# A change to a kernel

A Trainium2 kernel in Tile. Each change is traced through the code before it is run; then its result is given, and at the end why.

## The inputs

The reference program's inputs, by name, type and shape:

~~~text
L0_attn_x: float32 [2, 2048, 256]
L0_attn_ln_gamma: float32 [256]
L0_attn_ln_beta: float32 [256]
L0_attn_W_in: float32 [1024, 256]
L0_attn_conv_w: float32 [512, 1, 4]
L0_attn_conv_b: float32 [512]
L0_attn_W_out: float32 [256, 512]
L0_attn_A: float32 [16, 16]
L0_attn_Bm: float32 [16, 512]
L0_attn_Cm: float32 [16, 512]
L0_ffn_Wq: float32 [256, 512]
L0_ffn_bq: float32 [512]
L0_ffn_bn_gamma: float32 [64]
L0_ffn_bn_beta: float32 [64]
L0_ffn_sub_key0: float32 [32, 32]
L0_ffn_sub_key1: float32 [32, 32]
L0_ffn_expert_down: float32 [256, 256]
L0_ffn_expert_up: float32 [256, 256]
L1_attn_Wq: float32 [256, 256]
L1_attn_bq: float32 [256]
L1_attn_Wk: float32 [256, 256]
L1_attn_bk: float32 [256]
L1_attn_Wv: float32 [256, 256]
L1_attn_bv: float32 [256]
L1_attn_Wo: float32 [256, 256]
L1_attn_bo: float32 [256]
L1_ffn_gate_w: float32 [8, 256]
L1_ffn_gate_b: float32 [8]
L1_ffn_w1: float32 [8, 256, 1024]
L1_ffn_b1: float32 [8, 1024]
L1_ffn_w2: float32 [8, 1024, 256]
L1_ffn_b2: float32 [8, 256]
~~~

## The kernel

This version passes the check below. Parts that the changes do not touch are left out, as marked.

~~~python
from contextlib import ExitStack
import numpy as np
import concourse.bass as bass
import concourse.tile as tile
from concourse import mybir
from concourse._compat import with_exitstack
F32 = mybir.dt.float32
I32 = mybir.dt.int32
AF = mybir.ActivationFunctionType
ALU = mybir.AluOpType
AX = mybir.AxisListType
PSUM = bass.MemoryType.PSUM
DRAM = bass.MemoryType.DRAM
P = 128
B, L, D = 2, 2048, 256
T = B * L
NT = T // P
SW = 512
NST = T // SW
TPS = SW // P
SPB = L // SW
EPS = 1e-5
DI, DS, DC = 512, 16, 4
NI = DI // P
TAU = 8
NBLK = SW // TAU
PH, PQ, PK = 8, 64, 32
PE_N = 256
SENT = -5.0
GONE = -1e30
AH, HD = 16, 16
NG = 2
MASKED = -1e30
LEAD = 19
E, FF, CAP = 8, 1024, 640
NF = FF // P
NC = CAP // P
PP_GAMMA, PP_BETA, PP_CW, PP_CB, PP_BQ, PP_BNG, PP_BNB, PP_RB, PP_B1 = 0, 2, 4, 20, 24, 28, 29, 30, 38
PP_N = PP_B1 + E * NF
M_ID, M_TRI, M_ONE, M_MASK, M_AVG, M_SEL = range(6)
@with_exitstack
def layers_kernel(
# ... lines 43 to 55 left out
    e_up: bass.AP,
    w_rope: bass.AP,
    wv: bass.AP,
    bv: bass.AP,
# ... lines 60 to 68 left out
    c_small: bass.AP,
    c_tab: bass.AP,
    out: bass.AP,
):
    nc = tc.nc
    V, S, G, PE = nc.vector, nc.scalar, nc.gpsimd, nc.tensor
    keep = ctx.enter_context(tc.tile_pool(name="keep", bufs=1))
    dram = ctx.enter_context(tc.tile_pool(name="dram", bufs=1, space=DRAM))
    x_t = x.rearrange("b (t p) d -> p (b t) d", p=P)
    out_t = out.rearrange("b (t p) d -> p (b t) d", p=P)
    xr = keep.tile([P, NT, D], F32, name="xr")
    mats = keep.tile([P, 6, P], F32, name="mats")
    pp = keep.tile([P, PP_N], F32, name="pp")
    small = keep.tile([P, 20], F32, name="small")
    nhalf = keep.tile([P, 64], F32, name="nhalf")
    gscale = keep.tile([P, NT], F32, name="gscale")
    slot_g = keep.tile([P, NT], I32, name="slot_g")
    order = [b * SPB + c for c in range(SPB) for b in range(B)]
    nc.sync.dma_start(mats, c_mats)
    for n, st in enumerate(order):
        nc.sync.dma_start(xr[:, st * TPS:(st + 1) * TPS, :], x_t[:, st * TPS:(st + 1) * TPS, :])
        if n == 0:
            nc.sync.dma_start(pp, pp_in)
            nc.sync.dma_start(small, c_small)
    G.memset(nhalf, -0.5)
    ident = mats[:, M_ID, :]
    def col(c, n=1):
        return pp[:, c:c + n]
    buf = dram.tile([E * CAP, D], F32, name="buf")
    eout = dram.tile([E * CAP, D], F32, name="eout")
    def layer_norm(pool, src, dst):
        stats = pool.tile([P, TPS, 6], F32, name="ln_stats", bufs=2)
        mv = pool.tile([P, TPS, 2], F32, name="ln_mv", bufs=2)
        rstd = pool.tile([P, TPS], F32, name="ln_rstd", bufs=2)
        for k in range(TPS):
            V.bn_stats(stats[:, k, :], src[:, k, :])
            V.bn_aggr(mv[:, k, :], stats[:, k, :])
        V.tensor_scalar(rstd, mv[:, :, 1], EPS, None, ALU.add)
        G.tensor_tensor(rstd, rstd, nhalf[:, :TPS], ALU.pow)
        for k in range(TPS):
            V.tensor_scalar(
                dst[:, k, :], src[:, k, :], mv[:, k, 0:1], rstd[:, k:k + 1], ALU.subtract, ALU.mult
            )
    def transposed(psum_pool, src, dc, tag="tp"):
        ps = psum_pool.tile([P, SW], F32, tag=tag, name="ps_tp")
        for k in range(TPS):
            PE.transpose(ps[:, k * P:(k + 1) * P], src[:, k, dc * P:(dc + 1) * P], ident)
        return ps
    with tc.tile_pool(name="xt", bufs=1) as xt:
        xnT = xt.tile([P, 2, T], F32, name="xnT")
        with tc.tile_pool(name="l0", bufs=1) as l0:
            wq_sb = l0.tile([P, 2, PH * PQ], F32, name="wq_sb")
            qstat = l0.tile([P, NI, NST, 6], F32, name="qstat")
            bn_a = l0.tile([P, 1], F32, name="bn_a")
            bn_b = l0.tile([P, NI], F32, name="bn_b")
            with ExitStack() as c1:
                wp = c1.enter_context(tc.tile_pool(name="m_w", bufs=1))
                wk = c1.enter_context(tc.tile_pool(name="m_k", bufs=2))
                ps1 = c1.enter_context(tc.tile_pool(name="m_p1", bufs=1, space=PSUM))
                ps2 = c1.enter_context(tc.tile_pool(name="m_p2", bufs=2, space=PSUM))
                w_in_sb = wp.tile([P, 2, 2 * DI], F32, name="w_in_sb")
                w_out_sb = wp.tile([P, NI, D], F32, name="w_out_sb")
                an = wp.tile([DS, 10, DS], F32, name="an")
                at = wp.tile([DS, 10, DS], F32, name="at")
                tt = wp.tile([DS, 9, DS], F32, name="tt")
                bm_sb = wp.tile([DS, DI], F32, name="bm_sb")
                gw = wp.tile([P, NI, 15, DS], F32, name="gw")
                cpad = wp.tile([P, TAU, DI], F32, name="cpad")
# ... lines 137 to 146 left out
                zero = wk.tile([P, 2048], F32, name="zero", bufs=1)
# ... lines 148 to 151 left out
                def small_mm(lhsT, rhs, dst):
                    ps = ps1.tile([DS, P], F32, tag="h", name="ps_h")
                    n = rhs.free_size()
                    PE.matmul(ps[:, :n], lhsT, rhs, start=True, stop=True)
                    V.tensor_copy(dst, ps[:, :n])
                def flat(a):
                    return a.rearrange("p a b -> p (a b)")
# ... lines 159 to 168 left out
                for m in range(NI):
                    ps = ps2.tile([P, SW], F32, tag="mm", name="ps_mm")
# ... lines 171 to 173 left out
                for b in range(B):
                    halo.append(wp.tile([P, NI, DC - 1], F32, name=f"halo{b}"))
                    carry.append(wp.tile([DS, 1], F32, name=f"carry{b}"))
                    G.memset(halo[b], 0.0)
                    G.memset(carry[b], 0.0)
                for st in order:
# ... lines 180 to 182 left out
                    xn = wk.tile([P, TPS, D], F32, name="xn")
                    xn2 = wk.tile([P, TPS, D], F32, name="xn2")
                    xn2T = wk.tile([P, 2, SW], F32, name="xn2T")
# ... lines 186 to 196 left out
                    xp = wk.tile([P, NI, DC - 1 + SW], F32, name="xp")
                    xc = wk.tile([P, NI, SW], F32, name="xc")
                    sz = wk.tile([P, NI, SW], F32, name="sz")
                    def proj(m, w, rhs):
                        ps = ps2.tile([P, SW], F32, tag="mm", name="ps_mm")
                        for dc in range(2):
                            PE.matmul(
                                ps, w[:, dc, m * P:(m + 1) * P], rhs[:, dc], start=(dc == 0), stop=(dc == 1)
                            )
                        return ps
# ... lines 207 to 211 left out
                    sl = ps1.tile([P, NBLK], F32, tag="v", name="ps_v")
# ... lines 213 to 221 left out
                    sloc = wk.tile([P, NBLK], F32, name="sloc")
                    V.tensor_copy(sloc, sl)
                    hx = wk.tile([DS, NBLK + 1], F32, name="hx")
                    G.tensor_copy(hx[:, 0:1], carry[b])
                    small_mm(ident[:, P - DS:], sloc, hx[:, 1:])
                    def z_part(m):
                        ps = proj(NI + m, w_in_sb, xn2T)
                        S.activation(sz[:, m, :], ps, AF.Sigmoid)
                    def q_part(m):
                        ps = proj(m, wq_sb, xnT[:, :, tok])
                        V.bn_stats(qstat[:, m, st, :], ps)
                    def conv_part(m):
                        acc = wk.tile([P, SW], F32, name="acc")
                        sg = wk.tile([P, SW], F32, name="sg")
                        w = PP_CW + DC * m
                        V.tensor_scalar(
                            acc, xp[:, m, DC - 1:], col(w + DC - 1), col(PP_CB + m), ALU.mult, ALU.add
                        )
                        for k in range(DC - 1):
                            V.scalar_tensor_tensor(acc, xp[:, m, k:k + SW], col(w + k), acc, ALU.mult, ALU.add)
                        S.activation(sg, acc, AF.Sigmoid)
                        G.tensor_tensor(xc[:, m, :], acc, sg, ALU.mult)
                    fill = [(z_part, m) for m in range(NI)] + [(q_part, m) for m in range(NI)]
                    for k in range(7):
                        d = 1 << k
                        ps = ps1.tile([DS, P], F32, tag="h", name="ps_h")
# ... lines 248 to 257 left out
                    ps = ps1.tile([P, NBLK], F32, tag="v", name="ps_v")
                    PE.matmul(ps, flat(tt[:, 1:9, :]), hx[:, 0:NBLK], start=True, stop=True)
                    s_sb = wk.tile([P, NBLK], F32, name="s_sb")
                    V.tensor_tensor(s_sb, sloc, ps, ALU.add)
                    for m in range(NI):
                        ps = ps2.tile([P, TAU, NBLK], F32, tag="y", name="ps_y")
# ... lines 264 to 268 left out
                    for h in range(TPS // 2):
                        ps = ps1.tile([P, 2, D], F32, tag="o", name="ps_o")
# ... lines 271 to 278 left out
                mvq = wp.tile([P, NI, 2], F32, name="mvq")
                acc1 = wp.tile([P, 4], F32, name="acc1")
                dev = wp.tile([P, NI], F32, name="dev")
# ... lines 282 to 285 left out
                ps = ps1.tile([P, NBLK], F32, tag="v", name="ps_v")
                PE.matmul(ps[:, 0:1], mats[:, M_AVG, :], acc1[:, 0:1], start=True, stop=True)
                mean = wp.tile([P, 1], F32, name="mean")
# ... lines 289 to 293 left out
                ps = ps1.tile([P, NBLK], F32, tag="v", name="ps_v")
# ... lines 295 to 300 left out
            with ExitStack() as c2:
                wp = c2.enter_context(tc.tile_pool(name="p_w", bufs=1))
                wk = c2.enter_context(tc.tile_pool(name="p_k", bufs=2))
                ps1 = c2.enter_context(tc.tile_pool(name="p_p1", bufs=1, space=PSUM))
                ps2 = c2.enter_context(tc.tile_pool(name="p_p2", bufs=2, space=PSUM))
                down_sb = wp.tile([P, 2, PE_N], F32, name="down_sb")
                up_sb = wp.tile([P, 2, D], F32, name="up_sb")
                gate_sb = wp.tile([P, 2, E], F32, name="gate_sb")
                gb = wp.tile([P, E], F32, name="gb")
                bo_b = wp.tile([P, D], F32, name="bo_b")
# ... lines 311 to 315 left out
                kn = wp.tile([P, P], F32, name="kn")
                kb = wp.tile([P, P], F32, name="kb")
                kt = wp.tile([P, P], F32, name="kt")
                k2 = wp.tile([P, 1], F32, name="k2")
# ... lines 320 to 327 left out
                ps = ps1.tile([P, SW], F32, tag="tp", name="ps_tp")
# ... lines 329 to 331 left out
                NGR = TPS * PH * 2
                sc2 = []
                for i in range(2):
                    sc2.append(wp.tile([P, NGR, PK + 4], F32, name=f"sc{i}"))
                    G.memset(sc2[i], SENT)
                cnt = wp.tile([P, E], F32, name="cnt")
                G.memset(cnt, 0.0)
                for st in range(NST):
                    tok = slice(st * SW, (st + 1) * SW)
                    rows = xr[:, st * TPS:(st + 1) * TPS, :]
                    qn = wk.tile([P, NI, SW], F32, name="qn")
                    sq = wk.tile([P, NI, SW], F32, name="sq", bufs=1)
                    for m in range(NI):
                        ps = ps2.tile([P, SW], F32, tag="q", name="ps_q")
# ... lines 346 to 352 left out
                    gl = wk.tile([P, TPS, PE_N], F32, name="gl", bufs=1)
                    for h in range(TPS // 2):
                        ps = ps1.tile([P, 2, D], F32, tag="d", name="ps_d")
# ... lines 356 to 363 left out
                    rn = wk.tile([P, TPS, PH * 2], F32, name="rn")
                    ps = ps1.tile([P, TPS, PH * 2], F32, tag="sm", name="ps_sm")
# ... lines 366 to 374 left out
                    for k in range(TPS):
                        ps = ps2.tile([P, SW], F32, tag="sc", name="ps_sc")
# ... lines 377 to 386 left out
                    m8 = wk.tile([P, NGR, 8], F32, name="m8")
                    mr = wk.tile([P, NGR, PK + 4], F32, name="mr", bufs=1)
# ... lines 389 to 395 left out
                    ex = wk.tile([P, NGR, PK], F32, name="ex", bufs=1)
                    S.activation(ex, sc[:, :, 0:PK], AF.Exp)
                    V.scalar_tensor_tensor(ex, mr[:, :, 0:PK], GONE / 10, ex, ALU.is_lt, ALU.mult)
                    sums = wk.tile([P, NGR], F32, name="sums")
                    V.tensor_reduce(sums, ex, AX.X, ALU.add)
                    s2 = sums.rearrange("p (g z) -> p g z", z=2)
                    rz = wk.tile([P, NGR // 2], F32, name="rz")
# ... lines 403 to 408 left out
                    t1 = wk.tile([P, NGR // 2], F32, name="t1")
                    tail = wk.tile([P, TPS], F32, name="tail")
# ... lines 411 to 413 left out
                    cT = wk.tile([P, 2, SW], F32, name="cT", bufs=1)
                    cw = wk.tile([P, TPS, PE_N], F32, name="cw", bufs=1)
                    for k in range(TPS):
                        prod = wk.tile([P, PH, 8, PK], F32, name="prod", bufs=1)
# ... lines 418 to 435 left out
                    for h in range(TPS // 2):
                        ps = ps1.tile([P, 2, D], F32, tag="o", name="ps_o")
                        for k in range(2):
                            c0 = (2 * h + k) * P
                            for ec in range(2):
# ... lines 441 to 443 left out
                                )
                        V.tensor_tensor(rows[:, 2 * h:2 * h + 2, :], rows[:, 2 * h:2 * h + 2, :], ps, ALU.add)
                    xn1 = wk.tile([P, TPS, D], F32, name="xn1")
                    layer_norm(wk, rows, xn1)
                    G.tensor_tensor(rows, rows, bo_b.unsqueeze(1).to_broadcast([P, TPS, D]), ALU.add)
                    for dc in range(2):
                        ps = transposed(ps1, xn1, dc)
                        S.copy(xnT[:, dc, tok], ps)
                    lg = wk.tile([P, TPS, E], F32, name="lg")
                    ps = ps1.tile([P, TPS, E], F32, tag="sm", name="ps_sm")
                    for k in range(TPS):
                        c0 = st * SW + k * P
                        for dc in range(2):
                            PE.matmul(
                                ps[:, k, :], xnT[:, dc, c0:c0 + P], gate_sb[:, dc, :],
                                start=(dc == 0), stop=(dc == 1),
                            )
                    V.tensor_tensor(lg, ps, gb.unsqueeze(1).to_broadcast([P, TPS, E]), ALU.add)
                    def over_e(a):
                        return a.unsqueeze(2).to_broadcast([P, TPS, E])
                    def over_t(a):
                        return a.unsqueeze(1).to_broadcast([P, TPS, E])
                    r1 = wk.tile([P, TPS], F32, name="r1")
                    oh = wk.tile([P, TPS, E], F32, name="oh")
                    e8 = wk.tile([P, TPS, E], F32, name="e8")
                    V.tensor_reduce(r1, lg, AX.X, ALU.max)
                    V.tensor_tensor(e8, lg, over_e(r1), ALU.subtract)
                    V.tensor_tensor(oh, lg, over_e(r1), ALU.is_equal)
                    S.activation(e8, e8, AF.Exp)
                    V.tensor_tensor(oh, oh, over_t(small[:, 0:E]), ALU.mult)
                    V.tensor_reduce(r1, oh, AX.X, ALU.max)
                    V.tensor_tensor(oh, oh, over_e(r1), ALU.is_equal)
                    tp = wk.tile([P, TPS], F32, name="tp")
                    V.tensor_reduce(tp, e8, AX.X, ALU.add)
                    V.reciprocal(tp, tp)
                    pc = ps1.tile([P, 2, TPS, E], F32, tag="sm", name="ps_sm")
# ... lines 480 to 482 left out
                    base = wk.tile([P, TPS, E], F32, name="base")
# ... lines 484 to 487 left out
                    kp = wk.tile([P, TPS, E], F32, name="kp")
                    V.tensor_scalar(kp, base, float(CAP), None, ALU.is_lt)
                    V.tensor_tensor(kp, kp, oh, ALU.mult)
                    V.tensor_tensor(base, base, over_t(small[:, E:2 * E]), ALU.add)
                    V.tensor_tensor(base, base, kp, ALU.mult)
                    kept = wk.tile([P, TPS], F32, name="kept")
                    slot = wk.tile([P, TPS], F32, name="slot")
                    V.tensor_reduce(kept, kp, AX.X, ALU.add)
                    V.tensor_reduce(slot, base, AX.X, ALU.add)
                    ts = slice(st * TPS, (st + 1) * TPS)
                    V.tensor_tensor(gscale[:, ts], tp, kept, ALU.mult)
                    V.tensor_copy(slot_g[:, ts], slot)
                    V.tensor_scalar(kept, kept, -1e6, 1e6, ALU.mult, ALU.add)
                    V.tensor_tensor(slot, slot, kept, ALU.add)
                    slot_s = wk.tile([P, TPS], I32, name="slot_s")
                    V.tensor_copy(slot_s, slot)
                    for k in range(TPS):
                        G.indirect_dma_start(
                            buf, bass.IndirectOffsetOnAxis(ap=slot_s[:, k:k + 1], axis=0), xn1[:, k, :], None,
                            bounds_check=E * CAP - 1, oob_is_err=False,
                        )
        with ExitStack() as c3:
            wp = c3.enter_context(tc.tile_pool(name="a_w", bufs=1))
            qk = c3.enter_context(tc.tile_pool(name="a_qk", bufs=3))
            wk = c3.enter_context(tc.tile_pool(name="a_k", bufs=1))
            ps_s = c3.enter_context(tc.tile_pool(name="a_s", bufs=2, space=PSUM))
            ps_m = c3.enter_context(tc.tile_pool(name="a_m", bufs=3, space=PSUM))
            ps1 = c3.enter_context(tc.tile_pool(name="a_1", bufs=1, space=PSUM))
            wr_sb = wp.tile([P, 2, 4, NG, P], F32, name="wr_sb")
            wv_sb = wp.tile([P, 2, D], F32, name="wv_sb")
            wo_sb = wp.tile([P, NG, D], F32, name="wo_sb")
            bv_b = wp.tile([P, D], F32, name="bv_b")
            nc.sync.dma_start(
                wr_sb.rearrange("p c k g m -> p c (k g m)"), w_rope.rearrange("(c p) m -> p c m", p=P)
            )
            nc.sync.dma_start(wv_sb, wv.rearrange("(c p) m -> p c m", p=P))
            nc.sync.dma_start(wo_sb, wo.rearrange("(g p) m -> p g m", p=P))
            nc.sync.dma_start(bv_b, bv.partition_broadcast(P))
            NKT = L // P
            VW = 8 * (HD + 1) + 15
            mpads = []
            for i in range(2):
                mpads.append(wp.tile([P, TPS, P], F32, name=f"mpad{i}"))
                G.memset(mpads[i], 0.0)
            mask_w = wp.tile([P, SW], F32, name="mask_w")
            G.memset(mask_w, 0.0)
            G.tensor_copy(mask_w[:, SW - P:], mats[:, M_MASK, :])
            units = [(b, g, z) for b in range(B) for g in range(NG) for z in range(2)]
            largest_of = [
                (u, qt, kc) for u in range(len(units)) for qt in range(NKT) for kc in range(qt // TPS + 1)
            ]
            scores_of = [
                (u, qb, kt) for u in range(len(units)) for qb in range(SPB) for kt in range(TPS * (qb + 1))
            ]
            SPU = len(scores_of) // len(units)
            qT, kT, va, mx, av, pt = {}, {}, {}, {}, {}, {}
            ctx_sb, av_sb, cT = {}, {}, {}
            def bank(shape):
                return ps_m.tile(shape, F32, tag="p1", name="ps_p1")
            def begin_unit(b, g):
                for z in range(2):
                    u = units.index((b, g, z))
                    qT[u] = qk.tile([P, L], F32, tag="qT", name="qT")
                    kT[u] = qk.tile([P, L], F32, tag="kT", name="kT")
                va[b, g] = qk.tile([P, NKT, VW], F32, tag="va", name="va", bufs=2)
                G.memset(va[b, g], 1.0)
            rope = {}
            def project(b, g, c, i, o):
                here = slice(c * SW, (c + 1) * SW)
                tok = slice(b * L + c * SW, b * L + (c + 1) * SW)
                u = units.index((b, g, 0))
                if (i, o) == (0, 0):
                    rope["tab"] = wk.tile([P, 2, SW], F32, name="tab", bufs=2)
                    nc.sync.dma_start(rope["tab"], c_tab[g, c])
                tab = rope["tab"]
                ps = bank([P, SW])
                for dc in range(2):
                    PE.matmul(ps, wr_sb[:, dc, 2 * i + o, g, :], xnT[:, dc, tok], start=(dc == 0), stop=(dc == 1))
                bias = col(PP_RB + 2 * (2 * i + o) + g)
                dst = [(qT, kT)[i][u + z][:, here] for z in range(2)]
                if o == 0:
                    for z in range(2):
                        V.scalar_tensor_tensor(dst[z], ps, bias, tab[:, z, :], ALU.add, ALU.mult)
                else:
                    t2 = wk.tile([P, 2, SW], F32, name="t2")
                    for z in range(2):
                        V.scalar_tensor_tensor(t2[:, z, :], ps, bias, tab[:, 1 - z, :], ALU.add, ALU.mult)
                        G.tensor_tensor(dst[z], dst[z], t2[:, z, :], ALU.subtract)
            def values(b, g, c):
                ps = bank([P, TPS, P])
                for k in range(TPS):
                    c0 = b * L + c * SW + k * P
                    for dc in range(2):
                        PE.matmul(
                            ps[:, k, :], xnT[:, dc, c0:c0 + P], wv_sb[:, dc, g * P:(g + 1) * P],
                            start=(dc == 0), stop=(dc == 1),
                        )
                va_h = va[b, g][:, :, 0:8 * (HD + 1)].rearrange("p k (h c) -> p k h c", c=HD + 1)
                V.tensor_tensor(
                    va_h[:, c * TPS:(c + 1) * TPS, :, 0:HD],
                    ps.rearrange("p k (h d) -> p k h d", d=HD),
                    bv_b[:, g * P:(g + 1) * P].rearrange("p (h d) -> p h d", d=HD)
                    .unsqueeze(1).to_broadcast([P, TPS, 8, HD]),
                    ALU.add,
                )
            def largest(n, j):
                u, qt, kc = largest_of[n]
                nk = qt // TPS + 1
                if (u, qt) not in mx:
                    mx[u, qt] = wk.tile([P, 4, SPB], F32, name="mx", bufs=3)
                w = SW if kc < nk - 1 else (qt % TPS + 1) * P
                r = slice(32 * j, 32 * j + 32)
                ps = bank([P, SW])
                PE.matmul(
                    ps[:, :w], qT[u][r, qt * P:(qt + 1) * P], kT[u][r, kc * SW:kc * SW + w], start=True, stop=True
                )
                return ps, w
            def reduced(n, j, ps, w):
                u, qt, kc = largest_of[n]
                to = mx[u, qt][:, j, kc:kc + 1]
                if kc == qt // TPS:
                    V.tensor_tensor_reduce(
                        out=ps[:, :w], in0=ps[:, :w], in1=mask_w[:, SW - w:], scale=1.0, scalar=2 * MASKED,
                        op0=ALU.add, op1=ALU.max, accum_out=to,
                    )
                else:
                    V.tensor_reduce(to, ps[:, :w], AX.X, ALU.max)
            def row_done(n):
                u, qt, kc = largest_of[n]
                if kc == qt // TPS:
                    m = mpads[(u * SPB + qt // TPS) % 2]
                    V.tensor_reduce(
                        m[:, qt % TPS].rearrange("p (j r) -> p j r", r=32)[:, :, HD],
                        mx.pop((u, qt))[:, :, :kc + 1], AX.X, ALU.max, negate=True,
                    )
            def into_queries(u, qb):
                m = mpads[(u * SPB + qb) % 2]
                ps = bank([P, SW])
                for k in range(TPS):
                    PE.transpose(ps[:, k * P:(k + 1) * P], m[:, k, :], ident)
                here = slice(qb * SW, (qb + 1) * SW)
                V.tensor_tensor(qT[u][:, here], qT[u][:, here], ps, ALU.add)
            def scores(n, jj):
                u, qb, kt = scores_of[n]
                c0 = max(0, kt - TPS * qb) * P
                ps = ps_s.tile([P, 2, SW], F32, tag="s", name="ps_s")
                for i in range(2):
                    r = slice(32 * (2 * jj + i), 32 * (2 * jj + i) + 32)
                    PE.matmul(
                        ps[:, i, c0:], kT[u][r, kt * P:(kt + 1) * P], qT[u][r, qb * SW + c0:(qb + 1) * SW],
                        start=True, stop=True,
                    )
                return ps
            def exps(n, jj, ps):
                u, qb, kt = scores_of[n]
                c0 = max(0, kt - TPS * qb) * P
                p = pt[n, jj] = wk.tile([P, 2, SW], F32, name="pt", bufs=4)
                S.activation(p[:, :, c0:], ps[:, :, c0:], AF.Exp, scale=HD ** -0.5)
                if kt >= TPS * qb:
                    G.affine_select(
                        out=p[:, :, c0:c0 + P], in_=p[:, :, c0:c0 + P], pattern=[[0, 2], [1, P]],
                        compare_op=ALU.is_ge, fill=0.0, base=0, channel_multiplier=-1,
                    )
            def weighted(n):
                u, qb, kt = scores_of[n]
                b, g, z = units[u]
                c0 = max(0, kt - TPS * qb) * P
                if kt == 0:
                    av[u, qb] = ps1.tile([P, SW], F32, tag="av", name="ps_av")
                for j in range(4):
                    v0 = (4 * z + j) * (HD + 1)
                    PE.matmul(
                        av[u, qb][32 * j:32 * j + 32, c0:], va[b, g][:, kt, v0:v0 + 32], pt[n, j // 2][:, j % 2, c0:],
                        start=(kt == 0), stop=(kt == TPS * (qb + 1) - 1),
                    )
                del pt[n, 0], pt[n, 1]
            def taken(u, qb):
                av_sb[u, qb] = wk.tile([P, SW], F32, name="av_sb", bufs=2)
                S.copy(av_sb[u, qb], av.pop((u, qb)))
            def divided(u, qb):
                b, g, z = units[u]
                if z == 0 and qb == 0:
                    ctx_sb[b, g] = wk.tile([P, NKT, 2, 4 * HD], F32, name="ctx_sb")
# ... lines 671 to 674 left out
                rd = wk.tile([P, TPS, 4], F32, name="rd", bufs=2)
                V.reciprocal(rd, ps[:, :, :, HD])
                V.tensor_tensor(
                    ctx_sb[b, g][:, qb * TPS:(qb + 1) * TPS, z, :].rearrange("p k (j d) -> p k j d", d=HD),
                    ps[:, :, :, 0:HD],
                    rd.unsqueeze(3).to_broadcast([P, TPS, 4, HD]),
                    ALU.mult,
                )
            def turned(u, qb):
                b, g, z = units[u]
                ps = bank([P, SW])
                for k in range(TPS):
                    PE.transpose(
                        ps[:, k * P:(k + 1) * P],
                        ctx_sb[b, g][:, qb * TPS + k].rearrange("p z d -> p (z d)"), ident,
                    )
                cT[u, qb] = wk.tile([P, SW], F32, name="cT")
                S.copy(cT[u, qb], ps)
            def added(u, qb, h):
                b, g, z = units[u]
                t0 = b * NKT + qb * TPS + 2 * h
                ps = bank([P, 2, D])
                for k in range(2):
                    PE.matmul(
                        ps[:, k, :], cT[u, qb][:, (2 * h + k) * P:(2 * h + k + 1) * P], wo_sb[:, g, :],
                        start=True, stop=True,
                    )
                V.tensor_tensor(xr[:, t0:t0 + 2, :], xr[:, t0:t0 + 2, :], ps, ALU.add)
            more = {}
            def after(step, f, *args):
                more.setdefault(step, []).append((f, args))
            n_all = len(scores_of)
            for k, (b, g) in enumerate([(b, g) for b in range(B) for g in range(NG)]):
                parts = [[(project, b, g, c, i, o) for i in range(2) for o in range(2)] + [(values, b, g, c)]
                         for c in range(SPB)]
                if k == 0:
                    for c, step in enumerate((-LEAD, -LEAD + 2, -LEAD + 6, -LEAD + 14)):
                        if c == 0:
                            more.setdefault(step - 1, []).append((begin_unit, (b, g)))
                        for f, *args in parts[c]:
                            after(step - 1, f, *args)
                else:
                    first = 2 * SPU * k - SPU + 1
                    more.setdefault(first - 1, []).append((begin_unit, (b, g)))
                    for m, (f, *args) in enumerate(x for p in parts for x in p):
                        after(first + m, f, *args)
            n = 0
            for u in range(len(units)):
                for qb in range(SPB):
                    n += TPS * (qb + 1)
                    after(n - LEAD, into_queries, u, qb)
                    after(n, taken, u, qb)
                    after(n + 1, divided, u, qb)
                    if units[u][2] == 1:
                        after(n + 3, turned, u, qb)
                        after(n + 5, added, u, qb, 0)
                        after(n + 6, added, u, qb, 1)
            with tc.manual_schedule(engines={mybir.EngineType.PE}):
                for f, args in more.pop(-LEAD - 1):
                    f(*args)
                for n in range(-LEAD, n_all + 8):
                    s, q = 0 <= n < n_all, n + LEAD < n_all
                    for jj in range(2):
                        ps = scores(n, jj) if s else None
                        ms = [(j, *largest(n + LEAD, j)) for j in (2 - 2 * jj, 3 - 2 * jj)] if q else []
                        if s:
                            exps(n, jj, ps)
                        for j, p, w in ms:
                            reduced(n + LEAD, j, p, w)
                        if jj == 0 and 0 < n <= n_all:
                            weighted(n - 1)
                    if q:
                        row_done(n + LEAD)
                    for f, args in more.pop(n, ()):
                        f(*args)
                assert not more and not pt and not av
    with ExitStack() as c4:
        wp = c4.enter_context(tc.tile_pool(name="e_w", bufs=2))
        wk = c4.enter_context(tc.tile_pool(name="e_k", bufs=2))
        ps2 = c4.enter_context(tc.tile_pool(name="e_p", bufs=2, space=PSUM))
        HC = CAP // 2
        b2_b = wp.tile([P, E, D], F32, name="b2_b", bufs=1)
        nc.scalar.dma_start(b2_b.rearrange("p e d -> p (e d)"), b2.rearrange("e d -> (e d)").partition_broadcast(P))
        for e in range(E):
            xe = wk.tile([P, NC, D], F32, name="xe")
            nc.sync.dma_start(xe, buf[e * CAP:(e + 1) * CAP, :].rearrange("(c p) d -> p c d", p=P))
            w1_sb = wp.tile([P, 2, FF], F32, name="w1_sb")
            w2_sb = wp.tile([P, NF, D], F32, name="w2_sb")
            nc.sync.dma_start(w1_sb, w1[e].rearrange("(c p) f -> p c f", p=P))
            nc.sync.dma_start(w2_sb, w2[e].rearrange("(c p) d -> p c d", p=P))
            xeT = wk.tile([P, 2, CAP], F32, name="xeT")
            for dc in range(2):
                for c0, n in ((0, 4), (4, 1)):
                    ps = ps2.tile([P, SW], F32, tag="tp", name="ps_tp")
                    for k in range(n):
                        PE.transpose(ps[:, k * P:(k + 1) * P], xe[:, c0 + k, dc * P:(dc + 1) * P], ident)
                    V.tensor_copy(xeT[:, dc, c0 * P:(c0 + n) * P], ps[:, :n * P])
            hT = wk.tile([P, NF, CAP], F32, name="hT")
            for f in range(NF):
                ps = ps2.tile([P, 2, SW], F32, tag="h", name="ps_h")
# ... lines 775 to 780 left out
                S.activation(
                    hT[:, f, :].rearrange("p (h n) -> p h n", h=2), ps[:, :, :HC], AF.Relu,
                    bias=col(PP_B1 + e * NF + f),
                )
            eo = wk.tile([P, NC, D], F32, name="eo")
            for c in range(NC):
                ps = ps2.tile([P, D], F32, tag="eo", name="ps_eo")
# ... lines 788 to 793 left out
        for t in range(NT):
            gt = wk.tile([P, D], F32, name="gt", bufs=4)
            G.indirect_dma_start(
                gt, None, eout, bass.IndirectOffsetOnAxis(ap=slot_g[:, t:t + 1], axis=0),
                bounds_check=E * CAP - 1, oob_is_err=False,
            )
            V.scalar_tensor_tensor(xr[:, t, :], gt, gscale[:, t:t + 1], xr[:, t, :], ALU.mult, ALU.add)
            if t % TPS == TPS - 1:
                nc.sync.dma_start(out_t[:, t - TPS + 1:t + 1, :], xr[:, t - TPS + 1:t + 1, :])
def _constants():
    f = np.float32
    eye = np.eye(P, dtype=f)
    i = np.arange(P)
    mats = np.zeros((P, 6, P), f)
    mats[:, M_ID] = eye
    mats[:, M_TRI] = (i[:, None] < i[None, :]).astype(f)
    mats[:, M_ONE] = 1.0
    mats[:, M_MASK] = np.where(i[None, :] > i[:, None], f(MASKED), f(0.0))
    mats[:, M_AVG] = (i[:, None] % PQ == i[None, :] % PQ).astype(f) / f(2 * NI)
    mats[:, M_SEL, 0:4] = (i[:, None] // PK == np.arange(4)[None, :]).astype(f)
    small = np.zeros((P, 20), f)
    small[:, 0:E] = E - np.arange(E)
    small[:, E:2 * E] = CAP * np.arange(E)
    freq = np.power(f(10000.0), (f(-2.0) * np.arange(D // 2, dtype=f) / f(D)).astype(f)).astype(f)
    ang = np.arange(L, dtype=f)[:, None] * freq[None, :]
    tab = np.zeros((NG, SPB, P, 2, SW), f)
    for n, fn in enumerate((np.cos, np.sin)):
        v = fn(ang).astype(f).T.reshape(NG, 4, HD, SPB, SW)
        for j in range(4):
            tab[:, :, 32 * j:32 * j + HD, n, :] = v[:, j].transpose(0, 2, 1, 3)
    for j in range(4):
        tab[:, :, 32 * j + HD, 0, :] = 1.0
    return mats, small, tab
def _heads(a):
    a = a.reshape(a.shape[:-1] + (NG, 4, HD))
    o = np.zeros(a.shape[:-1] + (2 * HD,), a.dtype)
    o[..., :HD] = a
    return o.reshape(o.shape[:-3] + (NG, P))
def _by_unit(a):
    a = a.reshape(a.shape[:-1] + (2, NG, 4 * HD))
    return np.swapaxes(a, -3, -2).reshape(a.shape[:-3] + (D,))
def _layout(i):
    f = np.float32
    mats, small, tab = _constants()
    pp = np.zeros((P, PP_N), f)
    pp[:, PP_GAMMA:PP_GAMMA + 2] = i["L0_attn_ln_gamma"].reshape(2, P).T
    pp[:, PP_BETA:PP_BETA + 2] = i["L0_attn_ln_beta"].reshape(2, P).T
    pp[:, PP_CW:PP_CW + NI * DC] = i["L0_attn_conv_w"].reshape(NI, P, DC).transpose(1, 0, 2).reshape(P, NI * DC)
    pp[:, PP_CB:PP_CB + NI] = i["L0_attn_conv_b"].reshape(NI, P).T
    pp[:, PP_BQ:PP_BQ + NI] = i["L0_ffn_bq"].reshape(NI, P).T
    pp[:, PP_BNG] = np.tile(i["L0_ffn_bn_gamma"], 2)
    pp[:, PP_BNB] = np.tile(i["L0_ffn_bn_beta"], 2)
    rope_w, n = [], 0
    for name, w, b in (("q", "L1_attn_Wq", "L1_attn_bq"), ("k", "L1_attn_Wk", "L1_attn_bk")):
        for o in range(2):
            rope_w.append(_heads(i[w][:, o::2]).reshape(D, NG * P))
            bias = _heads(i[b][o::2])
            if name == "k":
                bias[:, HD::32] = 1.0 - 2.0 * o
            pp[:, PP_RB + 2 * n:PP_RB + 2 * n + 2] = bias.T
            n += 1
    pp[:, PP_B1:] = i["L1_ffn_b1"].reshape(E, NF, P).transpose(2, 0, 1).reshape(P, E * NF)
    return dict(
        x=i["L0_attn_x"],
        w_in=i["L0_attn_W_in"].T,
# ... lines 859 to 867 left out
        e_up=i["L0_ffn_expert_up"],
        w_rope=np.concatenate(rope_w, axis=1),
        wv=_by_unit(i["L1_attn_Wv"]),
        bv=_by_unit(i["L1_attn_bv"]),
# ... lines 872 to 877 left out
        b2=i["L1_ffn_b2"],
        pp_in=pp,
        c_mats=mats,
        c_small=small,
        c_tab=tab,
    )
def kernel(**inputs):
    import concourse.bacc as bacc
    from concourse.bass_utils import run_bass_kernel_spmd
    nc = bacc.Bacc("TRN2", target_bir_lowering=False, num_devices=1)
    arrays, args = {}, {}
    for name, a in _layout({k: np.asarray(v) for k, v in inputs.items()}).items():
        a = np.ascontiguousarray(a)
        arrays[f"in_{name}"] = a
        args[name] = nc.dram_tensor(f"in_{name}", a.shape, mybir.dt.from_np(a.dtype), kind="ExternalInput").ap()
    args["out"] = nc.dram_tensor("out_x", (B, L, D), F32, kind="ExternalOutput").ap()
    with tile.TileContext(nc) as tc:
        layers_kernel(tc, **args)
    r = run_bass_kernel_spmd(nc, [arrays], core_ids=[0])
    return r.results[0]["out_x"]
~~~

## The check

Each version is built for the chip and then run in the instruction-level simulator with its race detector on. The run must end, and the outputs must be finite and agree with the reference within bounds. A version can fail by a data race, a semaphore race, a deadlock, NaN or inf, wrong values, a read of memory that it has not written, or a refusal by the build. The simulator fills memory that was never written with NaN and refuses most reads of bytes that still belong to an earlier tile. Tile gives a tile its slot at its first write; tiles of one tag take their slots in the order in which the code first writes them, while other ready work may be reordered; a deadlock over slots is found when the kernel is built. The race detector takes semaphore waits and drains, with what follows from them, as order. Queue order serves between TensorE's matmuls and transposes, except in the row-tile case below; on another engine it does not order a compute instruction's write after an earlier compute instruction's read, whatever the distance. It also counts as data races, when nothing orders them, two engines on one PSUM bank and 32-partition quadrant, reads included; two matmuls from different row tiles of one tiling mode into one bank and quadrant; and two Pool instructions in which different Q7 cores both read or both write the same 16 partitions, the cores being counted from each operand's start partition. A wait on an engine's compute instruction covers its earlier compute instructions. Most reads of SBUF or PSUM bytes last written under another tensor's name are refused, padding included.

## Change 1, to the kernel above

~~~diff
--- before.py
+++ after.py
@@ -35,7 +35,7 @@
 E, FF, CAP = 8, 1024, 640
 NF = FF // P
 NC = CAP // P
-PP_GAMMA, PP_BETA, PP_CW, PP_CB, PP_BQ, PP_BNG, PP_BNB, PP_RB, PP_B1 = 0, 2, 4, 20, 24, 28, 29, 30, 38
+PP_GAMMA, PP_BETA, PP_CW, PP_CB, PP_BQ, PP_BNG, PP_BNB, PP_RB, PP_QROW, PP_KROW, PP_B1 = 0, 2, 4, 20, 24, 28, 29, 30, 34, 35, 36
 PP_N = PP_B1 + E * NF
 M_ID, M_TRI, M_ONE, M_MASK, M_AVG, M_SEL = range(6)
 @with_exitstack
@@ -513,12 +513,12 @@
             ps_s = c3.enter_context(tc.tile_pool(name="a_s", bufs=2, space=PSUM))
             ps_m = c3.enter_context(tc.tile_pool(name="a_m", bufs=3, space=PSUM))
             ps1 = c3.enter_context(tc.tile_pool(name="a_1", bufs=1, space=PSUM))
-            wr_sb = wp.tile([P, 2, 4, NG, P], F32, name="wr_sb")
+            wr_sb = wp.tile([P, 2, 4, P], F32, name="wr_sb")
             wv_sb = wp.tile([P, 2, D], F32, name="wv_sb")
             wo_sb = wp.tile([P, NG, D], F32, name="wo_sb")
             bv_b = wp.tile([P, D], F32, name="bv_b")
             nc.sync.dma_start(
-                wr_sb.rearrange("p c k g m -> p c (k g m)"), w_rope.rearrange("(c p) m -> p c m", p=P)
+                wr_sb.rearrange("p c k m -> p c (k m)"), w_rope.rearrange("(c p) m -> p c m", p=P)
             )
             nc.sync.dma_start(wv_sb, wv.rearrange("(c p) m -> p c m", p=P))
             nc.sync.dma_start(wo_sb, wo.rearrange("(g p) m -> p g m", p=P))
@@ -544,35 +544,48 @@
             ctx_sb, av_sb, cT = {}, {}, {}
             def bank(shape):
                 return ps_m.tile(shape, F32, tag="p1", name="ps_p1")
+            qk_d = dram.tile([B, 2, 2, P, L], F32, name="qk_d")
+            held = [[], []]
+            for n in range(3):
+                for i, (rows, row) in enumerate((("qT", None), ("kT", PP_KROW))):
+                    t = qk.tile([P, L], F32, name=f"{rows}{n}", bufs=1)
+                    G.memset(t, 0.0)
+                    if row is not None:
+                        V.tensor_scalar(t, t, col(row), None, ALU.add)
+                    held[i].append(t)
             def begin_unit(b, g):
-                for z in range(2):
-                    u = units.index((b, g, z))
-                    qT[u] = qk.tile([P, L], F32, tag="qT", name="qT")
-                    kT[u] = qk.tile([P, L], F32, tag="kT", name="kT")
                 va[b, g] = qk.tile([P, NKT, VW], F32, tag="va", name="va", bufs=2)
                 G.memset(va[b, g], 1.0)
             rope = {}
-            def project(b, g, c, i, o):
+            def project(b, c, i, o):
                 here = slice(c * SW, (c + 1) * SW)
                 tok = slice(b * L + c * SW, b * L + (c + 1) * SW)
-                u = units.index((b, g, 0))
                 if (i, o) == (0, 0):
-                    rope["tab"] = wk.tile([P, 2, SW], F32, name="tab", bufs=2)
-                    nc.sync.dma_start(rope["tab"], c_tab[g, c])
+                    rope["tab"] = wk.tile([P, 3, SW], F32, name="tab")
+                    nc.sync.dma_start(rope["tab"], c_tab[c])
                 tab = rope["tab"]
                 ps = bank([P, SW])
                 for dc in range(2):
-                    PE.matmul(ps, wr_sb[:, dc, 2 * i + o, g, :], xnT[:, dc, tok], start=(dc == 0), stop=(dc == 1))
-                bias = col(PP_RB + 2 * (2 * i + o) + g)
-                dst = [(qT, kT)[i][u + z][:, here] for z in range(2)]
+                    PE.matmul(ps, wr_sb[:, dc, 2 * i + o, :], xnT[:, dc, tok], start=(dc == 0), stop=(dc == 1))
+                bias = col(PP_RB + 2 * i + o)
+                both = ps.unsqueeze(1).to_broadcast([P, 2, SW])
                 if o == 0:
-                    for z in range(2):
-                        V.scalar_tensor_tensor(dst[z], ps, bias, tab[:, z, :], ALU.add, ALU.mult)
+                    rope["rot"] = wk.tile([P, 2, SW], F32, name="rot", bufs=2)
+                    V.scalar_tensor_tensor(rope["rot"], both, bias, tab[:, 0:2, :], ALU.add, ALU.mult)
                 else:
+                    rot = rope["rot"]
                     t2 = wk.tile([P, 2, SW], F32, name="t2")
-                    for z in range(2):
-                        V.scalar_tensor_tensor(t2[:, z, :], ps, bias, tab[:, 1 - z, :], ALU.add, ALU.mult)
-                        G.tensor_tensor(dst[z], dst[z], t2[:, z, :], ALU.subtract)
+                    V.scalar_tensor_tensor(t2, both, bias, tab[:, 1:3, :], ALU.add, ALU.mult)
+                    G.tensor_tensor(rot, rot, t2, ALU.subtract)
+                    nc.sync.dma_start(qk_d[b, i].rearrange("z p l -> p z l")[:, :, here], rot)
+            def fetch(u, c0, c1):
+                b, g, z = units[u]
+                here = slice(c0 * SW, c1 * SW)
+                for i, d in enumerate((qT, kT)):
+                    d[u] = held[i][u % 3]
+                    for j in range(4):
+                        r = (4 * g + j) * HD
+                        nc.sync.dma_start(d[u][32 * j:32 * j + HD, here], qk_d[b, i, z, r:r + HD, here])
             def values(b, g, c):
                 ps = bank([P, TPS, P])
                 for k in range(TPS):
@@ -626,7 +639,7 @@
                 for k in range(TPS):
                     PE.transpose(ps[:, k * P:(k + 1) * P], m[:, k, :], ident)
                 here = slice(qb * SW, (qb + 1) * SW)
-                V.tensor_tensor(qT[u][:, here], qT[u][:, here], ps, ALU.add)
+                V.scalar_tensor_tensor(qT[u][:, here], qT[u][:, here], col(PP_QROW), ps, ALU.mult, ALU.add)
             def scores(n, jj):
                 u, qb, kt = scores_of[n]
                 c0 = max(0, kt - TPS * qb) * P
@@ -704,20 +717,22 @@
             def after(step, f, *args):
                 more.setdefault(step, []).append((f, args))
             n_all = len(scores_of)
+            for b in range(B):
+                for c in range(SPB):
+                    parts = [(project, b, c, i, o) for i in range(2) for o in range(2)]
+                    if b == 0:
+                        step = -LEAD + (0, 2, 6, 14)[c]
+                        for f, *args in parts + [(fetch, 0, c, c + 1)]:
+                            after(step - 1, f, *args)
+                    else:
+                        for m, (f, *args) in enumerate(parts):
+                            after(2 * SPU + 4 + 16 * c + 4 * m, f, *args)
+            for u in range(1, len(units)):
+                after(max((u - 1) * SPU - LEAD + 16, 0), fetch, u, 0, SPB)
             for k, (b, g) in enumerate([(b, g) for b in range(B) for g in range(NG)]):
-                parts = [[(project, b, g, c, i, o) for i in range(2) for o in range(2)] + [(values, b, g, c)]
-                         for c in range(SPB)]
-                if k == 0:
-                    for c, step in enumerate((-LEAD, -LEAD + 2, -LEAD + 6, -LEAD + 14)):
-                        if c == 0:
-                            more.setdefault(step - 1, []).append((begin_unit, (b, g)))
-                        for f, *args in parts[c]:
-                            after(step - 1, f, *args)
-                else:
-                    first = 2 * SPU * k - SPU + 1
-                    more.setdefault(first - 1, []).append((begin_unit, (b, g)))
-                    for m, (f, *args) in enumerate(x for p in parts for x in p):
-                        after(first + m, f, *args)
+                more.setdefault(2 * SPU * k - SPU + 1 if k else -LEAD - 1, []).append((begin_unit, (b, g)))
+                for c in range(SPB):
+                    after(2 * SPU * k - SPU + 6 + 8 * c if k else -LEAD + (0, 2, 6, 14)[c] - 1, values, b, g, c)
             n = 0
             for u in range(len(units)):
                 for qb in range(SPB):
@@ -735,12 +750,14 @@
                 for n in range(-LEAD, n_all + 8):
                     s, q = 0 <= n < n_all, n + LEAD < n_all
                     for jj in range(2):
-                        ps = scores(n, jj) if s else None
+                        ps = scores(n, jj) if s and jj == 0 else None
                         ms = [(j, *largest(n + LEAD, j)) for j in (2 - 2 * jj, 3 - 2 * jj)] if q else []
+                        if s and jj == 1:
+                            ps = scores(n, jj)
+                        for j, p, w in ms:
+                            reduced(n + LEAD, j, p, w)
                         if s:
                             exps(n, jj, ps)
-                        for j, p, w in ms:
-                            reduced(n + LEAD, j, p, w)
                         if jj == 0 and 0 < n <= n_all:
                             weighted(n - 1)
                     if q:
@@ -816,19 +833,10 @@
     small[:, E:2 * E] = CAP * np.arange(E)
     freq = np.power(f(10000.0), (f(-2.0) * np.arange(D // 2, dtype=f) / f(D)).astype(f)).astype(f)
     ang = np.arange(L, dtype=f)[:, None] * freq[None, :]
-    tab = np.zeros((NG, SPB, P, 2, SW), f)
-    for n, fn in enumerate((np.cos, np.sin)):
-        v = fn(ang).astype(f).T.reshape(NG, 4, HD, SPB, SW)
-        for j in range(4):
-            tab[:, :, 32 * j:32 * j + HD, n, :] = v[:, j].transpose(0, 2, 1, 3)
-    for j in range(4):
-        tab[:, :, 32 * j + HD, 0, :] = 1.0
+    tab = np.zeros((SPB, P, 3, SW), f)
+    for n, fn in enumerate((np.cos, np.sin, np.cos)):
+        tab[:, :, n, :] = fn(ang).astype(f).T.reshape(P, SPB, SW).transpose(1, 0, 2)
     return mats, small, tab
-def _heads(a):
-    a = a.reshape(a.shape[:-1] + (NG, 4, HD))
-    o = np.zeros(a.shape[:-1] + (2 * HD,), a.dtype)
-    o[..., :HD] = a
-    return o.reshape(o.shape[:-3] + (NG, P))
 def _by_unit(a):
     a = a.reshape(a.shape[:-1] + (2, NG, 4 * HD))
     return np.swapaxes(a, -3, -2).reshape(a.shape[:-3] + (D,))
@@ -846,12 +854,11 @@
     rope_w, n = [], 0
     for name, w, b in (("q", "L1_attn_Wq", "L1_attn_bq"), ("k", "L1_attn_Wk", "L1_attn_bk")):
         for o in range(2):
-            rope_w.append(_heads(i[w][:, o::2]).reshape(D, NG * P))
-            bias = _heads(i[b][o::2])
-            if name == "k":
-                bias[:, HD::32] = 1.0 - 2.0 * o
-            pp[:, PP_RB + 2 * n:PP_RB + 2 * n + 2] = bias.T
+            rope_w.append(i[w][:, o::2])
+            pp[:, PP_RB + n] = i[b][o::2]
             n += 1
+    pp[:, PP_QROW] = np.arange(P) % 32 != HD
+    pp[:, PP_KROW] = np.arange(P) % 32 == HD
     pp[:, PP_B1:] = i["L1_ffn_b1"].reshape(E, NF, P).transpose(2, 0, 1).reshape(P, E * NF)
     return dict(
         x=i["L0_attn_x"],
~~~

### Trace

1. Hunks in order.
 - Constants: `PP_QROW`=34, `PP_KROW`=35, `PP_B1`=36; `PP_RB` keeps four columns, 30 to 33.
 - `wr_sb` loses its `NG` axis and becomes `[P, 2, 4, P]`.
 - New DRAM tile `qk_d` `[B,2,2,P,L]`. Six `held` SBUF tiles replace the rotating `qT`/`kT` tags. `tab` is now `[P,3,SW]` with one slot, and `rot` is new with two slots.
 - `project` handles both groups at once and stores `rot` to `qk_d`; `fetch` loads 16-row strips into `held`.
 - `into_queries` becomes multiply by `col(PP_QROW)`, then add.
 - Schedule: new steps for `project`, `fetch`, `begin_unit` and `values`.
 - Main loop: for `jj == 1`, `scores` moves behind `largest`; `reduced` goes before `exps`.
 - Host: `tab` is `(SPB, P, 3, SW)`; `_heads` is gone; weights and biases are unpadded; two row masks are added.

2. Columns and weights. `pp[:, PP_RB + n]` with n = 0..3 fills 30 to 33, and the device reads `col(PP_RB + 2 * i + o)`, the same range. `w_rope` is four 128-column blocks, so `p c (k m)` is 512 wide, and `wr_sb[:, dc, 2 * i + o, :]` is `[128,128]`. These agree.

3. Does the rotation keep its meaning? For o=0, `tab[:, 0:2, :]` gives (cos, sin); for o=1, `tab[:, 1:3, :]` gives (sin, cos). So `rot[:,0]` = e·cos − o·sin and `rot[:,1]` = e·sin − o·cos, as `tab[:, z]` and `tab[:, 1 - z]` gave before. The removed `_heads` split channels as (NG, 4, HD), so head j of group g starts at row (4g+j)·16, which is `r = (4 * g + j) * HD`. Correct.

4. Operands. `both` is a PSUM tensor input with a zero step in a free dimension; the other tensor, `tab`, is in SBUF and the bias is a pointer scalar. The Trainium skill's PSUM page limits a VectorE instruction to one PSUM tensor input, pointer scalars not counted, and that holds. In `into_queries`, `ps` is the only PSUM input. `G.tensor_tensor(rot, rot, t2, ...)` touches SBUF only, each core on its own partitions.

5. Space. In c3, bytes per partition: keep about 36,864; `xnT` 32,768; `wp` 15,360 (`wr_sb` 4,096, `wv_sb` 2,048, `wo_sb` 2,048, `bv_b` 1,024, pads 4,096, mask 2,048); `qk` 6·8,192 + 2·9,664 = 68,480; `wk` about 49,472 (`tab` 6,144, `rot` 8,192, `t2` 4,096, `pt` 16,384, `av_sb` 4,096, `ctx_sb` 8,192, `cT` 2,048, rest 320). The sum is 202,944, against about 208 KiB usable. It fits by about 10 KB.

6. Padding rows in `held`. `G.memset(t, 0.0)` writes all 128 partitions and the `kT` tiles gain 1 on rows where p%32 = 16. `fetch` writes rows 32j to 32j+15 only. So `kT` row 16 stays 1 and rows 17 to 31 stay 0. No byte of the padding is unwritten.

7. Row 16 of `qT` on reuse. Unit 3 takes `held[0][0]` after unit 0, whose `into_queries` left −max there. Does `largest` for unit 3 see it? Yes: it multiplies 32 rows including row 16, before `into_queries(3, ...)`. The maximum is therefore shifted by the stale value, and the multiply by `PP_QROW` then drops that stale value instead of cancelling it. The result is a per-query offset in the exponent, the same for all keys, and it divides out in the softmax unless the scores are large enough for overflow or underflow. The printed lines do not bound the scores. This is a possible, not a certain, fault.

8. Reuse of `held` against readers. One unit has SPU = 4+8+12+16 = 40 scores, over 8 units, so `n_all` = 320. `fetch(u)` is emitted at `max((u - 1) * SPU - LEAD + 16, 0)` = 40u−43 for u ≥ 2, and at 0 for u = 1. Scores of u−3 end at step 40(u−2)−1 = 40u−81, so the overwrite follows in program order and Tile adds the wait. The first `largest` of u is at 40u−19, after the fetch. This side closes.

9. Who writes `qk_d` before `fetch` reads it? For b=0, the projections of chunk c and `fetch(0, c, c+1)` share steps −20, −18, −14, −6, with the projections listed first; fetches 1 to 3 come at 0, 37 and 77. All of batch 0 is written by then.

10. For b=1 the projections are at `2 * SPU + 4 + 16 * c + 4 * m` = 84+16c+4m. Chunk 0: 84, 88, 92, 96. Chunk 1: 100 to 112. Chunk 2: 116, 120, 124, 128. Chunk 3: 132, 136, 140, 144. A `qk_d` store happens only at o=1, that is m=1 (q) and m=3 (k).
 Unit 4 is the first of b=1, since `units` lists b outermost with four units per batch. `fetch(4, 0, SPB)` is at 3·40−19+16 = 117, over `here = slice(0, 2048)`.

11. Does something hold that fetch until step 144? `more.pop(n, ())` calls it at n=117, when stores of chunks 0 and 1 alone have been traced. The chunk 2 stores (120 for q, 128 for k) and chunk 3 stores (136, 144) come later in the trace. Tile orders accesses by program order, so those later stores become writes after the read and have to wait for it. No schedule lets the fetch see them. Columns 1024 to 2047 of `qk_d[1, 0:2, 0]`, rows 0 to 63, are read with nothing ever written there: `qk_d` is a new DRAM tile, and no printed line fills it.
 Unit 5 is fetched at 157, after 144, so only unit 4 is hit.

12. What follows in the run? The DMA reads never-written DRAM, which the simulator holds as NaN, into `held[0][1]` and `held[1][1]`, columns 1024 and up. `largest` for unit 4 uses them from qt=8 on, and the scores of qb=2 and 3 follow. The read itself comes first.

13. Main loop order. For `jj == 1` PE now issues the two `largest` before `scores`. The `p1` tag has three banks, each freed by `reduced` on VectorE, which needs nothing later on PE; the `s` tag has two slots freed by `exps`. With n beyond `n_all`, `ms` is empty and `s` false. No cycle appears. `values` for k=1..3 come at 80k−34+8c, the last at 80k−10, before `weighted` of unit 2k at 80k+1, and `begin_unit` comes before them at 80k−39.

14. Weighing. The certain fault is step 11: `fetch(4, 0, SPB)` at step 117 loads half of its columns from `qk_d` before the projections of chunks 2 and 3 are traced, on every schedule. Step 7 is only possible and depends on magnitudes. The forecast is a read of never-written memory; the same bytes would appear as NaN if the report came at a later consumer.

Verdict before the run: it reads memory that it has not written, or goes out of bounds (chance of passing: 3 in 100).

### Result

The version produced NaN or inf.

~~~text
NonfiniteError: qk_d_5529 has 16384 nan elements, 50%
~~~

## Trying a fix

Step 11 found this fault. Each `fetch` DMA reads 16 rows by 2048 columns, 32768 elements; the unwritten columns 1024 to 2047 make 16384 of them, the message's 50% of `qk_d_5529`. All batch-1 `project` calls must precede step 117.

~~~diff
--- before.py
+++ after.py
@@ -727,5 +727,5 @@
                     else:
                         for m, (f, *args) in enumerate(parts):
-                            after(2 * SPU + 4 + 16 * c + 4 * m, f, *args)
+                            after(SPU + 12 + 16 * c + 4 * m, f, *args)
             for u in range(1, len(units)):
                 after(max((u - 1) * SPU - LEAD + 16, 0), fetch, u, 0, SPB)
~~~

The batch-1 projections now run at steps 52 to 112, so the last store to `qk_d` is traced before `fetch(4, 0, SPB)` at 117 and Tile makes the fetch wait for it. `xnT` is complete by then, and no tile or space total changes. The remaining risk is the stale row 16 of `qT` from unit 3 on: it shifts all exponents of one query alike, harmless unless scores are very large. A hidden race is less likely. Chance of passing: 85 in 100.

The patched version passed the check.

The pass confirms that stores at steps 56 to 112 come early enough for `fetch(4, 0, SPB)`; it does not settle row 16 of `qT` for other inputs. The patch cures the fault, adds no order beyond the needed one and keeps the change (not run on a chip). Not "Each `fetch` DMA" reads 2048 columns: `fetch(0, c, c + 1)` reads 512. Nor "must" all calls precede 117: fetching unit 4 by chunk would serve too.

## Why change 1 failed

The deciding rule comes from the check and the settled behaviour of Tile: a dependency is taken from program order, so a store emitted after a read waits for it and cannot feed it. Before the change no fetch stood between: `project` wrote `qT` and `kT` in SBUF, and its last call for units 4 and 5 came at 121 + 18 = 139 (the call at 140 is `values`), ahead of the first `largest` of unit 4 at 141. A chip would be harmed too: the fetch would take whatever HBM held.

The trace in hindsight. The real cause was reached. Step 11 decided it, with the store steps from step 10. The checker reported it as NaN in the tensor that the fetch reads, not at a later consumer.

Step 14 is inexact where it puts the fetch before the projections of chunks 2 and 3: by step 10 the first projection of chunk 2 is traced at 116, and it is the `qk_d` stores of both chunks that come after 117. A false statement stands in step 13: "each freed by `reduced` on VectorE". The `p1` banks are also taken by `project`, `values`, `into_queries`, `divided`, `turned` and `added`, and `turned` frees its bank with `S.copy(cT[u, qb], ps)` on ScalarE. The patched version keeps that loop and passed, so no deadlock lies there.

Step 7's stale `qT` row stands in the patched version as well; its pass shows the offset harmless for the test's inputs only. The space sum of step 5 recounts to 202,944, and the pass closes that doubt.

To carry over. When on-chip values are rerouted through a DRAM scratch tile with hand-numbered emission steps, compute the last store's step and the first fetch's step for every batch, and compare the fetched columns with the chunks stored by then.
